# A change to a kernel

A Trainium2 kernel in raw Bass. Each change is traced through the code before it is run; then its result is given, and at the end why.

## The inputs

The reference program's inputs, by name, type and shape:

~~~text
x: float32 [6250, 96]
src: int32 [200000]
dst: int32 [200000]
edge_attr_32: float32 [200000, 32]
L0_gnn_W: float32 [96, 96]
L0_gnn_att_src: float32 [4, 24]
L0_gnn_att_dst: float32 [4, 24]
L0_gnn_gat_bias: float32 [96]
L0_gnn_proj_W: float32 [96, 96]
L0_gnn_proj_b: float32 [96]
L0_gnn_ln_g: float32 [96]
L0_gnn_ln_b: float32 [96]
L1_gnn_W1_msg: float32 [96, 96]
L1_gnn_W1_edge: float32 [32, 96]
L1_gnn_W1_root: float32 [96, 96]
L1_gnn_b1: float32 [96]
L1_gnn_W2_msg: float32 [96, 96]
L1_gnn_W2_edge: float32 [32, 96]
L1_gnn_W2_root: float32 [96, 96]
L1_gnn_b2: float32 [96]
L2_gnn_W1_l: float32 [96, 96]
L2_gnn_b1: float32 [96]
L2_gnn_W1_r: float32 [96, 96]
L2_gnn_W2_l: float32 [96, 96]
L2_gnn_b2: float32 [96]
L2_gnn_W2_r: float32 [96, 96]
L3_gnn_W1: float32 [96, 96]
L3_gnn_b1: float32 [96]
L3_gnn_W2: float32 [96, 96]
L3_gnn_b2: float32 [96]
L3_gnn_W3: float32 [96, 96]
L3_gnn_b3: float32 [96]
~~~

## The kernel

This version passes the check below. Parts that the changes do not touch are left out, as marked.

~~~python
from contextlib import ExitStack
import concourse.bass as bass
from concourse import mybir
P = 128
NODES = 6250
EDGES = 200000
DIM = 96
HEADS = 4
HDIM = DIM // HEADS
EDGE_DIM = 32
NB = -(-NODES // P)
NPAD = NB * P
LAST = NODES - (NB - 1) * P
GB = 7
NG = NB // GB
S = 8
T = -(-EDGES // (P * 2 * S)) * 2 * S
EPAD = P * T
ITERS = T // (2 * S)
SAMPLES = 7
RUN = T // SAMPLES
assert RUN * SAMPLES == T
# ... lines 23 to 41 left out
assert HALF == CS * 2 * ITERS and CHUNKS * CH == STEPS and CW == CH
# ... lines 43 to 52 left out
ATT, PROJ, MAX1, MAX2, MEAN1, MEAN2, GCN1, GCN2, GCN3 = range(9)
PHASE_COLS = [W0 + HEADS, DIM] + [2 * DIM] * 4 + [DIM] * 3
PASS_OF_PHASE = {ATT: 0, MAX1: 1, MAX2: 2, MEAN1: 3, MEAN2: 4, GCN1: 5, GCN2: 6, GCN3: 7}
GATHER_PASSES = 3
MAX_PASSES = (1, 2)
# ... lines 58 to 67 left out
def build(nc, x, src, dst, dst_before, src_tiles, dst_tiles, edge_attr, att_W, att_src, att_dst, gat_bias, proj_WT, proj_b, ln_g, ln_b,
# ... lines 69 to 73 left out
    def sem(name):
        return ctx.enter_context(nc.semaphore(name))
# ... lines 76 to 87 left out
    X = sb("X", [P, NB, DIM])
    CG = sb("CG", [P, 4 * S * W0 + NB * DIM])
# ... lines 90 to 189 left out
    E3, zself, mx, rden = small_G[:, 0:3], small_G[:, 3], small_G[:, 4], small_G[:, 5]
    stat = sb("stat", [P, 2, NB])
# ... lines 192 to 197 left out
    PREV = C[:, :, :].rearrange("p b d -> p (b d)")[:, T:2 * T].bitcast(I32)
    RAW = EG[:, 0:2 * TB_TILES * BF].bitcast(I32).rearrange("p (a c) -> p a c", a=2)
    RAW_T = BUF[:, 3 * T:3 * T + TB_TILES * BF].bitcast(I32)
    GK = EG[:, 0:(STEPS + 2) // 2].bitcast(F16)
    ROW_I = EG[0:1, 800:800 + 2 * STEPS].bitcast(I32).rearrange("p (a k) -> p a k", a=2)
    ROW_F = EG[0:1, 800 + STEPS:800 + 2 * STEPS]
    ROW_KEPT = EG[0:1, 800 + 2 * STEPS:800 + 2 * STEPS + STEPS // 2].bitcast(F16)
    TILE_PARTS = C[:, :, :].rearrange("p b d -> p (b d)")[:, 0:4 * TB_TILES * BF // 2].bitcast(BF16).rearrange(
        "p (a b h m) -> p a b h m", a=4, b=TB_TILES, h=2)
    hot0 = 4 * TB_TILES * BF // 2
    TILE_HOT = C[:, :, :].rearrange("p b d -> p (b d)")[:, hot0:hot0 + CH].bitcast(BF16).rearrange("p (s k) -> p s k", s=2)
    BEFORE = C[:, :, :].rearrange("p b d -> p (b d)")[:, hot0 + CH:hot0 + 2 * CH].bitcast(BF16).rearrange("p (s k) -> p s k", s=2)
    TK = C[:, :, :].rearrange("p b d -> p (b d)")[:, hot0 + 2 * CH:hot0 + 2 * CH + CH // 2].bitcast(F16)
    RUNS = EG[:, 0:2 * GB * RUN].bitcast(I32).rearrange("p (s j r) -> p s j r", s=2, j=GB)
    BELOW = EG[:, 2 * GB * RUN:3 * GB * RUN].rearrange("p (j r) -> p j r", j=GB)
    psX = ctx.enter_context(nc.psum_tensor("psX", [P, 1024], F32))
    psO = ctx.enter_context(nc.psum_tensor("psO", [P, 2048], F32))
    psA = ctx.enter_context(nc.psum_tensor("psA", [P, 512], F32))
    psB = ctx.enter_context(nc.psum_tensor("psB", [P, 512], F32))
    OUTG = psO[:, 0:GB * OUT_COLS].rearrange("p (j c) -> p j c", c=OUT_COLS)
    ETERM = psO[:, :].rearrange("p (s b c) -> p s b c", s=2, b=2)
    psM = [psA, psB, psX]
    STEP_PS = psO[:, :].rearrange("p (a k) -> p a k", a=4)[:, :, 0:CH]
    inputs_loaded = sem("inputs_loaded")
    pads_zeroed = sem("pads_zeroed")
    consts_made = sem("consts_made")
# ... lines 224 to 229 stand in the diff
    out_ready = sem("out_ready")
    out_used = sem("out_used")
    table_made = sem("table_made")
    table_stored = sem("table_stored")
    edges_loaded = sem("edges_loaded")
    beyond_ready = sem("beyond_ready")
    beyond_added = sem("beyond_added")
    runs_wanted = sem("runs_wanted")
    runs_loaded = [sem("runs_loaded0"), sem("runs_loaded1")]
    runs_read = sem("runs_read")
    starts_out = sem("starts_out")
    starts_stored = sem("starts_stored")
    ends_back = sem("ends_back")
    small_ready = sem("small_ready")
    small_done = sem("small_done")
    rows_out = sem("rows_out")
    ends_stored = sem("ends_stored")
    rowb_used = sem("rowb_used")
    rowb_loaded = sem("rowb_loaded")
    node_idx = sem("node_idx")
    starts_zeroed = sem("starts_zeroed")
    ad_made = sem("ad_made")
    ad_stored = sem("ad_stored")
    ad_scattered = sem("ad_scattered")
    ad_loaded = sem("ad_loaded")
# ... lines 255 to 300 left out
    sqrt_in = sem("sqrt_in")
    sqrt_done = sem("sqrt_done")
    end_gathered = [sem(f"end_gathered{g}") for g in range(NG)]
    end_free = sem("end_free")
    turn = {e: sem(f"turn_{e}") for e in ("pe", "act", "dve", "pool", "sp")}
    dve_step = sem("dve_step")
# ... lines 307 to 310 left out
    input_loads = [(X[:, 0:NB - 1, :], x[0:(NB - 1) * P, :].rearrange("(b p) d -> p b d", p=P)),
                   (X[0:LAST, NB - 1, :], x[(NB - 1) * P:NODES, :]),
# ... lines 313 to 317 left out
                   (WR[:, PROJ, 0:DIM], proj_WT),
                   (WR[:, MAX1, 0:DIM], m1_msg), (WR[:, MAX1, DIM:2 * DIM], m1_root),
                   (WR[:, MAX2, 0:DIM], m2_msg), (WR[:, MAX2, DIM:2 * DIM], m2_root),
                   (WE[:, 0, :], m1_edge), (WE[:, 1, :], m2_edge),
                   (WR[:, MEAN1, 0:DIM], s1_l), (WR[:, MEAN1, DIM:2 * DIM], s1_r),
                   (WR[:, MEAN2, 0:DIM], s2_l), (WR[:, MEAN2, DIM:2 * DIM], s2_r),
                   (WR[:, GCN1, 0:DIM], g1_W), (WR[:, GCN2, 0:DIM], g2_W), (WR[:, GCN3, 0:DIM], g3_W)]
# ... lines 325 to 330 left out
    def load_blocks(eng, name, n, exact16):
        half = slice(0, BLOCK // 2) if name == "sp" else slice(BLOCK // 2, BLOCK)
# ... lines 333 to 421 left out
    def _(sp):
# ... lines 423 to 444 left out
        def edge_pass(q):
# ... lines 446 to 468 left out
                    sp.sem_inc(turn["sp"], 1)
# ... lines 470 to 476 left out
            if q in MAX_PASSES:
                n0 = MAX_PASSES.index(q) * ITERS
                with sp.Fori(0, ITERS - 1) as i:
                    for s in range(2):
                        flush(i, s)
                        store(i, s)
                        sp.wait_ge(eterm_ready[s], i + (n0 + 1))
# ... lines 484 to 519 left out
        sp.wait_ge(end_free, GATHER_PASSES)
        for j in range(CS):
            sp.wait_ge(flushed[j], 16 + 16 * 2 * 2 * ITERS)
        load_blocks(sp, "sp", 0, True)
        sp.wait_ge(large_known, 1)
        flag = sp.value_load(large[0:1, 0:1], min_val=0, max_val=1)
        with sp.If(flag == 1):
            for m in range(2):
                if m:
                    sp.wait_ge(again_flushed, 16 * HALF + 16)
                sp.dma_start(STEP, step_cols[:, :, m * HALF:(m + 1) * HALF]).then_inc(again_steps_loaded, 16)
                sp.dma_start(ADDR, step_rows[:, m * HALF:(m + 1) * HALF]).then_inc(again_steps_loaded, 16)
                sp.wait_ge(again_steps_loaded, 32 * (m + 1))
                with sp.Fori(0, HALF) as k:
                    sp.wait_ge(again_acc, k + (m * HALF + 1))
                    sp.sem_inc(turn["sp"], 1)
                    row = sp.value_load(ADDR[0:1, bass.ds(k, 1)], min_val=0, max_val=TRASH + BG - 1)
                    sp.dma_start(counts[bass.ds(row, P, BG), :], ACC32).then_inc(again_flushed, 16)
            sp.wait_ge(again_flushed, 16 * STEPS + 16)
            with sp.Fori(0, NB) as b:
                sp.wait_ge(again_used, b + 1)
                sp.dma_start(CNT, blocks32[bass.ds(b, 1), :, :].rearrange("a p c -> (a p) c")).then_inc(again_loaded, 16)
            sp.wait_ge(again_used, NB + 1)
        for n in range(1, 8 - GATHER_PASSES):
            flag = sp.value_load(large[0:1, 0:1], min_val=0, max_val=1)
            with sp.If(flag == 0):
# ... lines 546 to 552 stand in the diff
    @block.tensor
    def _(pe):
        def node_phase(f):
            cols = PHASE_COLS[f]
            base = out_group_base(f, "rows")
            def transpose_group(g, j):
                pe.wait_ge(staged, g + (f * NG + 1))
                pe.sem_inc(turn["pe"], 1)
                for k in range(GB):
                    mm = pe.transpose(psX[0:DIM, k * P:(k + 1) * P],
                                      STG[:, (j * GB + k) * DIM:(j * GB + k + 1) * DIM], ident[:, :])
                mm.then_inc(transposed, 1)
            def multiply_group(g, j):
                pe.wait_ge(out_used, g + (base + 1))
                pe.sem_inc(turn["pe"], 1)
                for k in range(GB):
                    mm = pe.matmul(OUTG[:, k, 0:cols], XT[:, j, k * P:(k + 1) * P], WR[:, f, 0:cols], start=True, stop=True)
                mm.then_inc(out_ready, 1)
            transpose_group(0, 0)
            with pe.Fori(0, NG // 2) as i:
                for j in range(2):
                    pe.wait_ge(xt_copied, i * 2 + (f * NG + j + 1))
                    pe.sem_inc(turn["pe"], 1)
                    transpose_group(i * 2 + (j + 1), 1 - j)
                    multiply_group(i * 2 + j, j)
            pe.wait_ge(xt_copied, (f + 1) * NG)
            multiply_group(NG - 1, 0)
# ... lines 580 to 594 left out
        def edge_terms(q):
            m = MAX_PASSES.index(q)
            n0 = m * ITERS
            pe.wait_ge(out_used, out_group_base({1: MAX1, 2: MAX2}[q], "carry") + 1)
            with pe.Fori(0, ITERS) as i:
                for s in range(2):
                    pe.wait_ge(ea_loaded[s], i * 16 + 16 * (n0 + 1))
# ... lines 602 to 604 left out
                    for k in range(S):
                        mm = pe.matmul(ETERM[:, s, k // 4, (k % 4) * DIM:(k % 4 + 1) * DIM], EA[:, s, k, :],
                                       WE[:, n0 // ITERS, :], start=True, stop=True)
# ... lines 608 to 719 left out
        node_phase(ATT)
# ... lines 721 to 734 left out
        step_columns()
        carries(ATT, 0)
        node_phase(PROJ)
        for f in (MAX1, MAX2, MEAN1, MEAN2, GCN1, GCN2, GCN3):
            q = PASS_OF_PHASE[f]
            node_phase(f)
            if q in MAX_PASSES:
                edge_terms(q)
                carries(f, q)
            else:
                n = q - GATHER_PASSES
                if n == 0:
                    sum_by_counts(0, True)
                    small[0] += 1
                    pe.wait_ge(small_ready, small[0])
                    pe.transpose(psA[0:1, 0:P], most_all[:, :], ident[:, :]).then_inc(small_done, 1)
                    pe.wait_ge(large_known, 1)
                    flag = pe.value_load(large[0:1, 0:1], min_val=0, max_val=1)
                    with pe.If(flag == 1):
                        count_and_sum_again()
                else:
                    flag = pe.value_load(large[0:1, 0:1], min_val=0, max_val=1)
                    with pe.If(flag == 0):
                        sum_by_counts(n, True)
                    with pe.Else():
# ... lines 760 to 771 stand in the diff
                nc.scalar.copy(STG[:, g % 2 * GB * DIM:(g % 2 + 1) * GB * DIM].rearrange("p (j d) -> p j d", d=DIM),
                               rowsrc[:, g * GB:(g + 1) * GB, :]).then_inc(staged, 1)
            if f > 0:
                act.wait_ge(out_ready, base)
                act.sem_inc(turn["act"], 1)
            stage(0)
            stage(1)
            for g in range(NG):
                act.wait_ge(transposed, f * NG + g + 1)
# ... lines 781 to 786 stand in the diff
                else:
                    nc.scalar.copy(XT[:, g % 2, :], psX[0:DIM, 0:GB * P]).then_inc(xt_copied, 1)
                if g + 2 < NG:
                    stage(g + 2)
        def count_steps(m, i, s):
            act.wait_ge(counted, i * (2 * CS) + (m * HALF + s * CS + 1))
            act.sem_inc(turn["act"], 1)
            for j in range(CS):
                nc.scalar.activation(KI[:, j, :], ident[:, :], ACT.Copy,
                                     scale=STEP[:, 4, bass.ds(i * (2 * CS) + (s * CS + j), 1)]).then_inc(keep_ready, 1)
            for j in range(CS):
                act.wait_ge(counted, i * (2 * CS) + (m * HALF + s * CS + j + 2))
                act.sem_inc(turn["act"], 1)
                act.wait_ge(flushed[j], i * 32 + 16 * (m * 2 * ITERS + s + 1))
                act.sem_inc(turn["act"], 1)
                nc.scalar.copy(ACC[:, j, :], psM[j % 2][:, 0:CW]).then_inc(acc_ready, 1)
        def edge_pass(q):
            def weights(i, s):
                act.wait_ge(exp_in, i * 2 + (s + 1))
                nc.scalar.activation(EX[:, :, :, :], EX[:, :, :, :], ACT.Exp).then_inc(exp_done, 1)
            def next_indices(i, s, steps):
                act.wait_ge(gathered[s], i * (16 * S) + 16 * S * (q * ITERS + 1))
                act.sem_inc(turn["act"], 1)
                nc.scalar.copy(idx[:, s, :], SRC[:, steps]).then_inc(idx_ready[s], 1)
            if q in MAX_PASSES:
# ... lines 812 to 819 left out
            for s in range(2):
                if q == 0:
                    weights(ITERS - 1, s)
                else:
                    count_steps(MAX_PASSES.index(q), ITERS - 1, s)
                if q < GATHER_PASSES - 1:
                    next_indices(ITERS - 1, s, slice(s * S, (s + 1) * S))
        exps = [2 * ITERS]
        def exp(ap):
            exps[0] += 1
            act.wait_ge(exp_in, exps[0])
            nc.scalar.activation(ap, ap, ACT.Exp).then_inc(exp_done, 1)
        roots = [0]
        def root(ap):
            roots[0] += 1
            act.wait_ge(sqrt_in, roots[0])
            nc.scalar.activation(ap, ap, ACT.Sqrt).then_inc(sqrt_done, 1)
        act.wait_ge(edges_loaded, EDGES_LOADED)
        act.wait_ge(inputs_loaded, ALL_LOADED)
        for s in range(2):
            nc.scalar.copy(idx[:, s, :], SRC[:, s * S:(s + 1) * S]).then_inc(idx_ready[s], 1)
        node_phase(ATT)
        root(dis[:, :])
        for c in range(CHUNKS):
            act.wait_ge(stage_ready, c + 1)
            act.dma_start(step_cols[:, :, c * CH:(c + 1) * CH], STAGE[:, c % 2, :, :]).then_inc(stage_stored[c % 2], 16)
        act.wait_ge(step_row_ready, 1)
        act.dma_start(step_rows, ROW_I[:, 0, :]).then_inc(step_row_stored, 16)
# ... lines 848 to 860 stand in the diff
                n = PASS_OF_PHASE[f] - GATHER_PASSES
                if n == 0:
                    act.wait_ge(end_free, GATHER_PASSES)
                    for j in range(CS):
                        act.wait_ge(flushed[j], 16 + 16 * 2 * 2 * ITERS)
                    load_blocks(act, "act", 0, True)
                    act.wait_ge(large_known, 1)
                else:
                    flag = act.value_load(large[0:1, 0:1], min_val=0, max_val=1)
                    with act.If(flag == 0):
# ... lines 871 to 877 stand in the diff
        steps = [0, 0]
        def link(ins, behind=0):
            steps[0] += 1
            ins.then_inc(dve_step, 1)
            dve.wait_ge(dve_step, steps[1] + (steps[0] - behind))
        def per(v, n, w):
            return v.unsqueeze(2).broadcast_to([P, n, w])
        def row(j, n):
            return rows[:, j:j + 1, :].broadcast_to([P, n, DIM])
        tt = nc.vector.tensor_tensor
        ts = nc.vector.tensor_scalar
        stt = nc.vector.scalar_tensor_tensor
        nc.vector.memset(X[96:P, NB - 1, :], 0.0).then_inc(pads_zeroed, 1)
        link(nc.vector.memset(all_edges[:, :], float(EPAD)))
        link(nc.vector.memset(ones_b[:, :], 1.0))
        link(nc.vector.memset(zeros_b[:, :], 0.0))
        dve.wait_ge(consts_made, 5)
        dve.wait_ge(edges_loaded, EDGES_LOADED)
        link(nc.vector.tensor_copy(samples[:, :], DST[:, 0:T:RUN]))
        for j in range(SAMPLES):
            if j >= 2:
                dve.wait_ge(beyond_added, j - 1)
            ts(BEYOND[:, j % 2, :], NODE_IOTA, samples[:, j:j + 1], None, ALU.is_gt).then_inc(beyond_ready, 1)
        link(nc.vector.tensor_copy(iota16[:, :], NODE_IOTA[:, 0:CH]))
        link(nc.vector.memset(ones16[:, :], 1.0))
        link(nc.vector.tensor_copy(node_f[:, :], node_i[:, :]))
        dve.wait_ge(beyond_added, SAMPLES)
        link(ts(run_f[:, :], psA[:, 0:NB], -1.0, 0.0, ALU.add, ALU.max))
        link(nc.vector.tensor_copy(run_i[:, :], run_f[:, :]))
        dve.sem_inc(runs_wanted, 1)
        link(nc.vector.memset(H[:, :, :], 0.0))
        dve.sem_inc(filled, 1)
        link(nc.vector.memset(ones[:, :], 1.0))
        link(nc.vector.memset(onesrow[:, :], 0.0))
        link(nc.vector.memset(onesrow[:, HDIM:SW:HW], 1.0))
        link(nc.vector.memset(Rm[:, :, :], 0.0))
        link(nc.vector.tensor_copy(bound[:, 0:1], bound_i[:, :]))
        link(ts(bound[:, 1:2], bound[:, 0:1], float(T), None, ALU.add))
        dve.wait_ge(inputs_loaded, ALL_LOADED)
        link(nc.vector.memset(WR[:, ATT, HDIM:SW:HW], 0.0))
        for a in range(2):
            link(tt(attp[:, a, :].rearrange("k (h w) -> k h w", w=HDIM),
                    WR[:, ATT, 0:SW].rearrange("k (h w) -> k h w", w=HW)[:, :, 0:HDIM],
                    attv[:, a, :].rearrange("k (h w) -> k h w", w=HDIM), ALU.mult))
            link(nc.vector.reduce_sum(WR[:, ATT, SW + a * HEADS:SW + (a + 1) * HEADS],
                                      attp[:, a, :].rearrange("k (h w) -> k h w", w=HDIM), AX.X))
        dve.sem_inc(weights_made, 1)
        dve.sem_inc(out_used, 1)
        dve.sem_inc(rows_used[0], 1)
        dve.sem_inc(rows_used[1], 1)
        dve.sem_inc(block_seen, 3)
        dve.sem_inc(sums_used, 3)
        dve.sem_inc(sums_ready, 3)
        dve.sem_inc(counted, 1)
        dve.sem_inc(acc_ready, 2)
# ... lines 933 to 947 stand in the diff
            link(tt(V, V, stat[:, 0, here].unsqueeze(2).broadcast_to([P, GB, DIM]), ALU.subtract))
            link(tt(tmp, V, V, ALU.mult))
            link(nc.vector.reduce_sum(stat[:, 1, here], tmp, AX.X))
        def take_rows(f, g, here):
# ... lines 952 to 965 stand in the diff
                tt(R[:, here, :], OUTG[:, :, DIM:2 * DIM], row(b, GB), ALU.add).then_inc(out_used, 1)
# ... lines 967 to 973 stand in the diff
                dve.wait_ge(table_made, g + (PASS_OF_PHASE[f] * NG + 1))
                dve.sem_inc(out_used, 1)
                split(here, g)
# ... lines 977 to 987 stand in the diff
            if f in PASS_OF_PHASE:
                dve.wait_ge(table_made, (PASS_OF_PHASE[f] + 1) * NG)
            dve.wait_ge(out_used, out_group_base(f, "rows") + NG + 1)
        for g in range(NG):
            here = slice(g * GB, (g + 1) * GB)
            dve.wait_ge(out_ready, g + 1)
            tt(TB0[:, here, :], OUTG[:, :, 0:W0], onesrow[:, :].unsqueeze(1).broadcast_to([P, GB, W0]),
               ALU.add).then_inc(table_made, 1)
            ts(ADN[:, here, :], OUTG[:, :, W0:W0 + HEADS], 1.0, None, ALU.mult).then_inc(out_used, 1)
            dve.wait_ge(runs_loaded[g % 2], 16 * GB * (g // 2 + 1))
            link(tt(BELOW, RUNS[:, g % 2, :, :], node_f[:, here].unsqueeze(2).broadcast_to([P, GB, RUN]), ALU.is_lt))
            dve.sem_inc(runs_read, 1)
            link(nc.vector.reduce_sum(inner[:, here], BELOW, AX.X))
        dve.wait_ge(table_made, NG)
        dve.wait_ge(out_used, NG + 1)
        dve.sem_inc(ad_made, 1)
        def step_columns():
            known = slice(0, GROUPS // GB)
            link(nc.vector.memset(tile_ends[:, :, :], 8000.0))
            dve.wait_ge(ends8_loaded, 16)
            link(nc.vector.tensor_copy(ends8_i[known, 0, :], ends8[known, :]))
            link(ts(ends8_i[known, 0, :], ends8_i[known, 0, :], 8, None, ALU.logical_shift_right))
            link(tt(ends8_i[known, 0, :], ends8_i[known, 0, :], ends8_i[known, 1, :], ALU.add))
            for c in range(CHUNKS):
                link(ts(tile_ends[known, c, :], ends8_i[known, 0, :], -float(c * CH), None, ALU.add))
            dve.wait_ge(tiles_loaded, 32)
            link(ts(RAW_T, RAW[:, 0, :], 7, None, ALU.logical_shift_right))
            link(stt(RAW[:, 1, :], RAW[:, 1, :], float(NB), RAW_T, ALU.mult, ALU.add))
            for a, (raw, bits) in enumerate(((1, 0xFF), (1, 0xFF00), (1, 0xFF0000), (0, P - 1))):
                link(ts(RAW_T, RAW[:, raw, :], bits, None, ALU.bitwise_and))
# ... lines 1018 to 1021 left out
            for c in range(CHUNKS):
                group = GK[:, 1 + c * CH:1 + (c + 1) * CH]
                for col in range(GB):
# ... lines 1025 to 1027 left out
                    ts(BEFORE[:, n % 2, :], iota16[:, :], tile_ends[:, c, col:col + 1], None, ALU.is_ge).then_inc(before_ready, 1)
# ... lines 1029 to 1031 left out
                for b in tile_blocks(c):
                    if hots >= 2:
                        dve.wait_ge(hot_used, hots - 1)
                    ts(TILE_HOT[:, hots % 2, :], TK, node_f[:, b:b + 1], None, ALU.is_equal).then_inc(hot_ready, 1)
# ... lines 1036 to 1048 left out
            link(ts(ROW_I[:, 1, :], row, BG - 1, None, ALU.bitwise_and))
            link(ts(row, row, 4, 11, ALU.logical_shift_right, ALU.logical_shift_left))
# ... lines 1051 to 1067 left out
        link(ts(valid[:, :], degN[:, :], 1.0, None, ALU.min))
        link(stt(nf[:, :], valid[:, :], -float(2 * EPAD), startN[:, :], ALU.mult, ALU.add))
        link(ts(nf[:, :], nf[:, :], float(2 * EPAD), None, ALU.add))
        link(nc.vector.tensor_copy(dst0[:, :], DST[:, 0:1]))
        nc.vector.tensor_copy(start_i[:, :], nf[:, :]).then_inc(node_idx, 1)
        link(ts(lastf[:, :], ends[:, :], -1.0, 0.0, ALU.add, ALU.max))
        dve.sem_inc(rows_out, 1)
        dve.wait_ge(node_idx, 1)
        link(ts(nf[:, :], endN[:, :], -1.0, 0.0, ALU.add, ALU.max))
        link(nc.vector.tensor_copy(last_i[:, :], nf[:, :]))
        link(tt(same[:, :], DST, PREV, ALU.is_equal))
        link(nc.vector.tensor_reduce(whole[:, :], same[:, :], AX.X, ALU.min))
        link(ts(wdiag[:, :], ident[:, :], whole[:, 0:1], None, ALU.mult))
        dve.sem_inc(small_ready, 1)
        link(nc.vector.memset(same[:, 0:1], 0.0))
        link(ts(reset[:, :], same[:, :], -1.0, BIG, ALU.add, ALU.mult))
        dve.wait_ge(rowb_loaded, 16)
        link(ts(SEL16, ROWB, bound[:, 0:1], None, ALU.is_ge))
        link(stt(SEL16, ROWB, bound[:, 1:2], SEL16, ALU.is_lt, ALU.mult))
        dve.sem_inc(rowb_used, 1)
        link(ts(vpen[:, :], valid[:, :], -1.0, BIG, ALU.add, ALU.mult))
        link(ts(rcnt[:, :], degN[:, :], 1.0, None, ALU.max))
        link(nc.vector.reciprocal(rcnt[:, :], rcnt[:, :]))
        link(ts(dis[:, :], degN[:, :], 1.0, None, ALU.add))
        roots = [1]
        dve.sem_inc(sqrt_in, 1)
        dve.wait_ge(sqrt_done, 1)
        link(nc.vector.reciprocal(dis[:, :], dis[:, :]))
        dve.wait_ge(small_done, 3)
        link(nc.vector.tensor_copy(wrow[:, :], psA[0:W0, 0:P]))
        link(ts(wneg[:, :], wrow[:, :], -1.0, BIG, ALU.add, ALU.mult))
# ... lines 1099 to 1103 left out
        link(ts(cpen[:, :], psB[:, 0:NB], -1.0, BIG, ALU.add, ALU.mult))
# ... lines 1105 to 1118 left out
        def attention_pass():
            base = steps[0]
            with dve.Fori(0, ITERS) as i:
                for s in range(2):
                    here = bass.ds(i * (2 * S) + s * S, S)
                    steps[1] = i * (2 * ATT_LINKS)
# ... lines 1125 to 1150 left out
                assert steps[0] - base == 2 * ATT_LINKS
            steps[0] = base + 2 * ATT_LINKS * ITERS
            steps[1] = 0
        ATT_LINKS = 2 + HEADS + 3 + 2 + 1 + 2 * S
        def running_pass(q):
            base = steps[0]
# ... lines 1157 to 1164 left out
            with dve.Fori(0, ITERS) as i:
                for s in range(2):
                    dve.wait_ge(counted, i * (2 * CS) + (m * HALF + s * CS + 1))
                    dve.sem_inc(turn["dve"], 1)
                    for j in range(CS):
                        column = bass.ds(i * (2 * CS) + (s * CS + j), 1)
                        for a in range(2):
                            ts(RHS[:, j, a, :], iota16[:, :], STEP[:, a, column], None, ALU.is_equal).then_inc(onehot_ready, 1)
                            ts(LO[:, j, a, :], iota16[:, 0:P], STEP[:, 2 + a, column], None, ALU.is_equal).then_inc(onehot_ready, 1)
                    steps[1] = i * (2 * links)
# ... lines 1175 to 1179 left out
                    for h in range(2):
                        ks = slice(4 * h, 4 * h + 4)
# ... lines 1182 to 1188 left out
                assert steps[0] - base == 2 * links
            steps[0] = base + 2 * links * ITERS
            steps[1] = 0
# ... lines 1192 to 1198 left out
        def carries(f, q):
# ... lines 1200 to 1233 left out
            start = steps[0]
            with dve.Fori(0, NG) as g:
                steps[1] = g
# ... lines 1237 to 1239 left out
                if q == 0:
                    link(ts(CQ[:, here, :], OUTG[:, :, 0:W0], 1.0, None, ALU.mult))
# ... lines 1242 to 1245 left out
            steps[0] = start + (steps[0] - start) * NG
            steps[1] = 0
        def finish_maxima(f, q, g):
            here = slice(g * GB, (g + 1) * GB)
            part = EGW[:, here, :]
            dve.wait_ge(end_gathered[g], 16 * GB * (q + 1))
            link(tt(part, part, C[:, here, :], ALU.max))
            link(tt(part, part, per(valid[:, here], GB, DIM), ALU.mult))
            link(tt(part, part, R[:, here, :], ALU.add))
            if f == MAX1:
                link(stt(C[:, here, :], part, 0.01, part, ALU.mult, ALU.max))
                dve.sem_inc(rows_ready, 1)
            else:
                link(stt(part, part, 0.01, part, ALU.mult, ALU.max))
                link(tt(X[:, here, :], X[:, here, :], part, ALU.add))
                center(X[:, here, :], part, here)
        def finish_block(f, here):
            part = EGW[:, here, :]
            if f in (MEAN1, MEAN2):
                link(stt(part, part, rcnt[:, here], R[:, here, :], ALU.mult, ALU.add))
            else:
                link(tt(part, part, TBW[:, here, :], ALU.add))
                link(stt(part, part, dis[:, here], row({GCN1: B_G1, GCN2: B_G2, GCN3: B_G3}[f], 1), ALU.mult, ALU.add))
            if f in (MEAN1, GCN1, GCN2):
                link(ts(part, part, 0.0, None, ALU.max))
            else:
                link(tt(X[:, here, :], X[:, here, :], part, ALU.add))
                link(nc.vector.reduce_sum(stat[:, 0, here], X[:, here, :], AX.X))
                link(ts(stat[:, 0, here], stat[:, 0, here], 1.0 / DIM, None, ALU.mult))
                link(ts(X[:, here, :], X[:, here, :], stat[:, 0, here], None, ALU.subtract))
                link(tt(part, X[:, here, :], X[:, here, :], ALU.mult))
                link(nc.vector.reduce_sum(stat[:, 1, here], part, AX.X))
        def sum_of_parts(ps, into):
            return nc.vector.reduce_sum(into, ps[:, 0:3 * DIM].rearrange("p (a w) -> p w a", w=DIM), AX.X)
        def sum_by_counts(f, n):
# ... lines 1281 to 1296 left out
            base = steps[0]
            links = {MEAN1: 2, MEAN2: 7, GCN1: 3, GCN2: 3, GCN3: 8}[f]
            with dve.Fori(0, NB // 3) as i:
                for j in range(3):
                    steps[1] = i * (3 * links)
                    take_block(i, j, bass.ds(i * 3 + j, 1))
            assert steps[0] - base == 3 * links
            steps[0] = base + 3 * links * (NB // 3)
            steps[1] = 0
            take_block(NB // 3, 0, slice(NB - 1, NB))
            if n == 0:
                dve.wait_ge(block_seen, NB + 3)
                link(nc.vector.tensor_reduce(most_all[:, :], MOST, AX.X, ALU.max))
                small_sent()
                small_got()
                link(nc.vector.tensor_reduce(most_row[:, :], psA[0:1, 0:P], AX.X, ALU.max))
                link(ts(most_row[:, :], most_row[:, :], 256.0, None, ALU.is_ge))
# ... lines 1314 to 1317 left out
                with dve.If(flag == 1):
                    nc.vector.memset(ACC32, 0.0).then_inc(again_step, 1)
                    dve.wait_ge(again_step, 1)
                    for m in range(2):
                        dve.wait_ge(again_steps_loaded, 32 * (m + 1))
                        with dve.Fori(0, HALF) as k:
                            dve.wait_ge(again_flushed, k * 16 + 16 * (m * HALF + 1))
                            dve.sem_inc(turn["dve"], 1)
                            column = bass.ds(k, 1)
                            for a in range(2):
                                ts(RHS[:, 0, a, :], iota16[:, :], STEP[:, a, column], None, ALU.is_equal).then_inc(again_hot, 1)
                                ts(LO[:, 0, a, :], iota16[:, 0:P], STEP[:, 2 + a, column], None, ALU.is_equal).then_inc(again_hot, 1)
                            dve.wait_ge(again_counted, k + (m * HALF + 1))
                            dve.sem_inc(turn["dve"], 1)
                            stt(ACC32, ACC32, STEP[:, 4, column], psA[:, 0:CW], ALU.mult, ALU.add).then_inc(again_acc, 1)
                    dve.wait_ge(again_acc, STEPS)
                    dve.sem_inc(again_step, AGAIN_LINKS - 1)
                    dve.sem_inc(again_taken, 1)
                    with dve.Fori(0, NB) as b:
                        dve.wait_ge(again_used, b + 2)
                        dve.sem_inc(turn["dve"], 1)
                        part = EGW[:, bass.ds(b, 1), :]
                        here = bass.ds(b, 1)
                        sum_of_parts(psA, part.rearrange("p a w -> p (a w)")).then_inc(again_step, 1)
                        dve.wait_ge(again_step, b * AGAIN_LINKS + (AGAIN_LINKS + 1))
                        dve.sem_inc(turn["dve"], 1)
                        again(stt(part, part, rcnt[:, here], R[:, here, :], ALU.mult, ALU.add), b * AGAIN_LINKS + (AGAIN_LINKS + 2))
                        again(ts(part, part, 0.0, None, ALU.max), b * AGAIN_LINKS + (AGAIN_LINKS + 3))
                        dve.sem_inc(again_taken, 1)
        AGAIN_LINKS = 3
        def again(ins, count):
# ... lines 1349 to 1354 stand in the diff
            dve.sem_inc(sqrt_in, 1)
            dve.wait_ge(sqrt_done, roots[0])
            link(nc.vector.reciprocal(stat[:, 1, :], stat[:, 1, :]))
        def scale_x():
            inverse_deviations()
            for g in range(NG):
                here = slice(g * GB, (g + 1) * GB)
                link(tt(X[:, here, :], X[:, here, :], per(stat[:, 1, here], GB, DIM), ALU.mult))
                dve.sem_inc(rows_ready, 1)
        dve.sem_inc(end_free, 1)
        attention_pass()
        carries(ATT, 0)
# ... lines 1367 to 1374 stand in the diff
            link(tt(mx[:, here, :], mx[:, here, :], zself[:, here, :], ALU.max))
            link(tt(E3[:, 0, here, :], EG0[:, here, SW:W0], mx[:, here, :], ALU.subtract))
            link(tt(E3[:, 1, here, :], CQ[:, here, SW:W0], mx[:, here, :], ALU.subtract))
            link(tt(E3[:, 2, here, :], zself[:, here, :], mx[:, here, :], ALU.subtract))
            dve.sem_inc(exp_in, 1)
            dve.wait_ge(exp_done, 2 * ITERS + 3 + g)
            for j, V in enumerate((EG0, CQ, TB0)):
                Vh = V[:, here, 0:SW].rearrange("p b (h w) -> p b h w", w=HW)
                link(tt(Vh, Vh, E3[:, j, here, :].unsqueeze(3).broadcast_to([P, GB, HEADS, HW]), ALU.mult))
            link(tt(EG0[:, here, 0:SW], EG0[:, here, 0:SW], CQ[:, here, 0:SW], ALU.add))
            link(tt(EG0[:, here, 0:SW], EG0[:, here, 0:SW], TB0[:, here, 0:SW], ALU.add))
            link(nc.vector.reciprocal(rden[:, here, :], EG0[:, here, HDIM:SW:HW]))
# ... lines 1387 to 1421 stand in the diff
                    scale_x()
                else:
                    dve.sem_inc(rows_ready, NG)
    ctx.close()
_INS = ["x", "src", "dst", "dst_before", "src_tiles", "dst_tiles", "edge_attr", "L0_gnn_W", "L0_gnn_att_src", "L0_gnn_att_dst",
        "L0_gnn_gat_bias", "L0_gnn_proj_WT", "L0_gnn_proj_b", "L0_gnn_ln_g", "L0_gnn_ln_b",
        "L1_gnn_W1_msg", "L1_gnn_W1_edge", "L1_gnn_W1_root", "L1_gnn_b1",
        "L1_gnn_W2_msg", "L1_gnn_W2_edge", "L1_gnn_W2_root", "L1_gnn_b2",
        "L2_gnn_W1_l", "L2_gnn_b1", "L2_gnn_W1_r", "L2_gnn_W2_l", "L2_gnn_b2", "L2_gnn_W2_r",
        "L3_gnn_W1", "L3_gnn_b1", "L3_gnn_W2", "L3_gnn_b2", "L3_gnn_W3", "L3_gnn_b3"]
def kernel(**inputs):
    import numpy as _np
    import concourse.bacc as _bacc
    from concourse import mybir as _mybir
    from concourse.bass_utils import run_bass_kernel_spmd as _run
    src = _np.arange(-EDGES, EPAD - EDGES, dtype=_np.int32)
    src[:EDGES] = inputs["src"]
    dst = _np.full((EPAD + 1,), NODES, _np.int32)
    dst[1:EDGES + 1] = inputs["dst"]
    attr = _np.zeros((EPAD, EDGE_DIM), _np.float32)
    attr[:EDGES] = inputs["edge_attr_32"]
    laid = dict(inputs)
    tiles = _np.zeros((2, TB_TILES * P, BF), _np.int32)
    tiles[1] = NPAD + P
    tiles[0, :TILES] = src.reshape(TILES, BF)
# ... lines 1447 to 1463 left out
~~~

## The check

Each version is built for the chip and then run in the instruction-level simulator with its race detector on. The run must end, and the outputs must be finite and agree with the reference within bounds. A version can fail by a data race, a semaphore race, a deadlock, NaN or inf, wrong values, a read of memory that it has not written, or a refusal by the build. The simulator fills memory that was never written with NaN and refuses most reads of bytes that still belong to an earlier tile.

## Change 1, to the kernel above

~~~diff
--- before.py
+++ after.py
@@ -224,6 +224,7 @@
     filled = sem("filled")
     weights_made = sem("weights_made")
     rows_ready = sem("rows_ready")
+    attended = sem("attended")
     staged = sem("staged")
     transposed = sem("transposed")
     xt_copied = sem("xt_copied")
@@ -546,7 +547,7 @@
                 load_blocks(sp, "sp", n, True)
             with sp.Else():
                 load_blocks(sp, "sp", n, False)
-        sp.wait_ge(rows_ready, 9 * NG)
+        sp.wait_ge(rows_ready, 8 * NG)
         sp.dma_start(out[0:(NB - 1) * P, :].rearrange("(b p) d -> p b d", p=P), X[:, 0:NB - 1, :]).then_inc(out_stored, 16)
         sp.dma_start(out[(NB - 1) * P:NODES, :], X[0:LAST, NB - 1, :]).then_inc(out_stored, 16)
         sp.wait_ge(out_stored, 32)
@@ -760,12 +761,17 @@
                         sum_by_counts(n, False)
     @block.scalar
     def _(act):
-        def node_phase(f):
+        def node_phase(f, before_stage=None):
             rowsrc = X if f in (ATT, MAX1, MEAN1, GCN1) else C if f in (PROJ, MAX2) else EGW
             base = out_group_base(f, "rows")
             def stage(g):
-                if f > 0:
-                    act.wait_ge(rows_ready, (f - 1) * NG + g + 1)
+                if before_stage:
+                    before_stage(g)
+                if f == PROJ:
+                    act.wait_ge(attended, g + 1)
+                    act.sem_inc(turn["act"], 1)
+                elif f > PROJ:
+                    act.wait_ge(rows_ready, (f - 2) * NG + g + 1)
                     act.sem_inc(turn["act"], 1)
                 if g >= 2:
                     act.wait_ge(transposed, f * NG + g - 1)
@@ -781,6 +787,8 @@
                 if g >= 2:
                     act.wait_ge(out_ready, base + g - 1)
                     act.sem_inc(turn["act"], 1)
+                if before_stage and g + 2 >= NG:
+                    before_stage(g + 2)
                 if f == PROJ:
                     nc.scalar.activation(XT[:, g % 2, :], psX[0:DIM, 0:GB * P], ACT.Identity,
                                          bias=gbT[:, 0:1]).then_inc(xt_copied, 1)
@@ -848,13 +856,23 @@
         edge_pass(0)
         exp(QT[:, 1, :])
         exp(QT[:, 3, :])
-        for g in range(NG):
-            exp(E3[:, :, g * GB:(g + 1) * GB, :])
-        node_phase(PROJ)
-        root(stat[:, 1, :])
-        root(stat[:, 1, :])
+        def group_of(g):
+            return slice(g * GB, (g + 1) * GB)
+        def exps_and_roots(i):
+            if i - 3 in range(NG):
+                root(stat[:, 1, group_of(i - 3)])
+            if i - 4 in range(NG):
+                root(stat[:, 1, group_of(i - 4)])
+            if i < NG:
+                exp(E3[:, :, group_of(i), :])
+        def roots_of_rows(i):
+            if i < NG:
+                root(stat[:, 1, group_of(i)])
+        node_phase(PROJ, exps_and_roots)
+        exps_and_roots(NG + 2)
+        exps_and_roots(NG + 3)
         for f in (MAX1, MAX2, MEAN1, MEAN2, GCN1, GCN2, GCN3):
-            node_phase(f)
+            node_phase(f, roots_of_rows if f == MEAN1 else None)
             if PASS_OF_PHASE[f] < GATHER_PASSES:
                 edge_pass(PASS_OF_PHASE[f])
             else:
@@ -871,7 +889,7 @@
                         load_blocks(act, "act", n, True)
                     with act.Else():
                         load_blocks(act, "act", n, False)
-            if f in (MAX2, MEAN2, GCN3):
+            if f in (MEAN2, GCN3):
                 root(stat[:, 1, :])
     @block.vector
     def _(dve):
@@ -933,15 +951,17 @@
         dve.sem_inc(again_used, 1)
         dve.sem_inc(again_flushed, 16)
         SPLIT_LINKS = 2
-        PROJ_LINKS = 7
         def split(here, g):
-            n0 = steps[0]
-            steps[1] = g * SPLIT_LINKS
+            looped = g is not None
+            if looped:
+                n0 = steps[0]
+                steps[1] = g * SPLIT_LINKS
             rest = EGW[:, here, :]
             link(nc.vector.tensor_copy(PARTS[:, here, 0:DIM], TBW[:, here, :]))
             link(tt(rest, TBW[:, here, :], PARTS[:, here, 0:DIM], ALU.subtract))
             dve.sem_inc(rest_made, 1)
-            steps[0] = n0
+            if looped:
+                steps[0] = n0
         def center(V, tmp, here):
             link(nc.vector.reduce_sum(stat[:, 0, here], V, AX.X))
             link(ts(stat[:, 0, here], stat[:, 0, here], 1.0 / DIM, None, ALU.mult))
@@ -952,14 +972,10 @@
             dve.wait_ge(out_ready, g + (out_group_base(f, "rows") + 1))
             dve.sem_inc(turn["dve"], 1)
             if f == PROJ:
-                n0 = steps[0]
-                steps[1] = g * PROJ_LINKS
                 link(tt(C[:, here, :], OUTG[:, :, 0:DIM], X[:, here, :], ALU.add))
                 dve.sem_inc(out_used, 1)
                 link(tt(C[:, here, :], C[:, here, :], row(PB, GB), ALU.add))
                 center(C[:, here, :], EGW[:, here, :], here)
-                assert steps[0] == n0 + PROJ_LINKS
-                steps[0] = n0
             elif f in (MAX1, MAX2, MEAN1, MEAN2):
                 ts(TBW[:, here, :], OUTG[:, :, 0:DIM], 1.0, None, ALU.mult).then_inc(table_made, 1)
                 b = {MAX1: B_M1, MAX2: B_M2, MEAN1: B_S1, MEAN2: B_S2}[f]
@@ -967,7 +983,7 @@
                 if f in (MEAN1, MEAN2):
                     dve.wait_ge(table_made, g + (PASS_OF_PHASE[f] * NG + 1))
                     dve.sem_inc(turn["dve"], 1)
-                    split(here, g)
+                    split(here, g if f == MEAN2 else None)
             else:
                 tt(TBW[:, here, :], OUTG[:, :, 0:DIM], dis[:, here].unsqueeze(2).broadcast_to([P, GB, DIM]),
                    ALU.mult).then_inc(table_made, 1)
@@ -977,11 +993,8 @@
         def node_rows(f):
             with dve.Fori(0, NG) as g:
                 take_rows(f, g, bass.ds(g * GB, GB))
-            if f in (MEAN1, MEAN2, GCN1, GCN2, GCN3):
+            if f in (MEAN2, GCN1, GCN2, GCN3):
                 steps[0] += SPLIT_LINKS * NG
-                steps[1] = 0
-            if f == PROJ:
-                steps[0] += PROJ_LINKS * NG
                 steps[1] = 0
             rows_taken(f)
         def rows_taken(f):
@@ -1349,6 +1362,20 @@
             ins.then_inc(again_step, 1)
             dve.wait_ge(again_step, count)
             dve.sem_inc(turn["dve"], 1)
+        def group_of(g):
+            return slice(g * GB, (g + 1) * GB)
+        def variance_sent(here):
+            link(ts(stat[:, 1, here], stat[:, 1, here], 1.0 / DIM, 1e-5, ALU.mult, ALU.add))
+            roots[0] += 1
+            dve.sem_inc(sqrt_in, 1)
+            return roots[0]
+        def deviation_got(here, n):
+            dve.wait_ge(sqrt_done, n)
+            link(nc.vector.reciprocal(stat[:, 1, here], stat[:, 1, here]))
+        def scale_group(g):
+            here = group_of(g)
+            link(tt(X[:, here, :], X[:, here, :], per(stat[:, 1, here], GB, DIM), ALU.mult))
+            dve.sem_inc(rows_ready, 1)
         def inverse_deviations():
             link(ts(stat[:, 1, :], stat[:, 1, :], 1.0 / DIM, 1e-5, ALU.mult, ALU.add))
             roots[0] += 1
@@ -1367,8 +1394,8 @@
         link(tt(zself[:, :, :], TB0[:, :, SW:W0], ADN[:, :, :], ALU.add))
         link(stt(zself[:, :, :], zself[:, :, :], 0.2, zself[:, :, :], ALU.mult, ALU.max))
         link(tt(CQ[:, :, SW:W0], CQ[:, :, SW:W0], per(cpen[:, :], NB, HEADS), ALU.add))
-        for g in range(NG):
-            here = slice(g * GB, (g + 1) * GB)
+        def finish_attention(g):
+            here = group_of(g)
             dve.wait_ge(end_gathered[g], 16 * GB)
             link(tt(EG0[:, here, SW:W0], EG0[:, here, SW:W0], per(vpen[:, here], GB, HEADS), ALU.add))
             link(tt(mx[:, here, :], EG0[:, here, SW:W0], CQ[:, here, SW:W0], ALU.max))
@@ -1387,35 +1414,49 @@
             link(tt(C[:, here, :].rearrange("p b (h w) -> p b h w", w=HDIM),
                     EG0[:, here, 0:SW].rearrange("p b (h w) -> p b h w", w=HW)[:, :, :, 0:HDIM],
                     rden[:, here, :].unsqueeze(3).broadcast_to([P, GB, HEADS, HDIM]), ALU.mult))
-            dve.sem_inc(rows_ready, 1)
-        node_rows(PROJ)
-        inverse_deviations()
-        for g in range(NG):
-            here = slice(g * GB, (g + 1) * GB)
+            dve.sem_inc(attended, 1)
+        def normalize_attention(g):
+            here = group_of(g)
             rows_c = C[:, here, :]
             link(tt(rows_c, rows_c, per(stat[:, 1, here], GB, DIM), ALU.mult))
             link(tt(rows_c, rows_c, row(LG, GB), ALU.mult))
             link(tt(rows_c, rows_c, row(LB, GB), ALU.add))
             link(tt(X[:, here, :], X[:, here, :], rows_c, ALU.add))
             center(X[:, here, :], rows_c, here)
-        scale_x()
+        projected, normalized = {}, {}
+        for i in range(NG + 4):
+            if i < NG:
+                finish_attention(i)
+            if i - 2 in range(NG):
+                take_rows(PROJ, i - 2, group_of(i - 2))
+                projected[i - 2] = variance_sent(group_of(i - 2))
+            if i - 3 in range(NG):
+                deviation_got(group_of(i - 3), projected[i - 3])
+                normalize_attention(i - 3)
+                normalized[i - 3] = variance_sent(group_of(i - 3))
+            if i - 4 in range(NG):
+                deviation_got(group_of(i - 4), normalized[i - 4])
+                scale_group(i - 4)
+        rows_taken(PROJ)
         for f in (MAX1, MAX2, MEAN1, MEAN2, GCN1, GCN2, GCN3):
             q = PASS_OF_PHASE[f]
-            if f != MAX2:
+            if f not in (MAX2, MEAN1):
                 node_rows(f)
             if q < GATHER_PASSES:
                 running_pass(q)
                 carries(f, q)
-                for g in range(NG):
-                    finish_maxima(f, q, g)
-                    if f == MAX1 and g >= 2:
-                        take_rows(MAX2, g - 2, slice((g - 2) * GB, (g - 1) * GB))
-                if f == MAX1:
-                    for g in range(NG - 2, NG):
-                        take_rows(MAX2, g, slice(g * GB, (g + 1) * GB))
-                    rows_taken(MAX2)
-                else:
-                    scale_x()
+                sent = {}
+                for i in range(NG + 2):
+                    if i < NG:
+                        finish_maxima(f, q, i)
+                        if f == MAX2:
+                            sent[i] = variance_sent(group_of(i))
+                    if f == MAX2 and i - 1 in range(NG):
+                        deviation_got(group_of(i - 1), sent[i - 1])
+                        scale_group(i - 1)
+                    if i - 2 in range(NG):
+                        take_rows({MAX1: MAX2, MAX2: MEAN1}[f], i - 2, group_of(i - 2))
+                rows_taken({MAX1: MAX2, MAX2: MEAN1}[f])
             else:
                 sum_by_counts(f, q - GATHER_PASSES)
                 if f in (MEAN2, GCN3):
~~~

### Trace

1. The hunks in order:
 - New semaphore `attended`.
 - SP's `rows_ready` wait drops from `9 * NG` to `8 * NG`.
 - ACT `node_phase` gains `before_stage`. PROJ waits on `attended`, and later phases use `(f - 2) * NG`.
 - A tail call of `before_stage` for g = 5, 6.
 - Exps and square roots move inside `node_phase(PROJ)`, and MEAN1 gets per-group roots. MAX2 loses its whole-array root.
 - DVE `split` gets an unlooped form, and `PROJ_LINKS` goes.
 - `take_rows(PROJ)` is unrolled, and MEAN1 leaves `node_rows`.
 - New helpers are `variance_sent`, `deviation_got`, `scale_group`.
 - `finish_attention`, `take_rows(PROJ)` and `normalize_attention` are interleaved over EG0/EGW, CQ, C, X and stat.
 - MAX2's finish is interleaved with `take_rows(MEAN1)` over TBW, R, PARTS and EGW.

2. Constants: NB = 49, NG = 7, GB = 7, DIM = 96, HEADS = 4. HDIM is 24. `E3` and the 0:HDIM slices suggest HW = 25 and W0 = 104, but those definitions are left out.

3. Do the `rows_ready` counts agree? The attention groups now increment `attended` 7 times. PROJ's `scale_group` adds 7, so MAX1 waits for g+1. MAX1's `finish_maxima` adds 7, so MAX2 waits for 7+g+1. MAX2's `scale_group` adds 7, so MEAN1 waits for 14+g+1. MEAN1, MEAN2 and GCN1 to GCN3 add 35. The total is 56 = `8 * NG`. This closes for every printed wait.

4. Does the order of roots agree between the engines in PROJ? Call the first root of group g A(g) and the second N(g).
 - DVE sends A0 at i=2; A1, N0 at i=3; A2, N1 at i=4; and so on to A6, N5 at i=8; N6 at i=9.
 - ACT runs A0 at call 3; A1, N0 at call 4; A4, N3 at call 7; A5, N4 at call 8; A6, N5 at call 9; N6 at call 10.
 The sequences match. Both sides have counted one root for `dis` (`roots = [1]`; `root(dis[:, :])`). `deviation_got` waits for the count returned by its own send.

5. Exp counts: ACT has 2*ITERS+2 after the two QT calls, so group g is number 2*ITERS+3+g. That is what `finish_attention` waits for.

6. Can PROJ deadlock? First trips:
 - ACT `stage(0)` does exp 0, waits `attended` 1 and copies. `stage(1)` does the same for group 1.
 - PE does T0, ACT copies XT0, PE does T1 (staged 2) and M0.
 - ACT `stage(2)` needs exp 2 and `attended` 3. DVE gives both at i=2 before its `take_rows(PROJ, 0)`.
 - That take needs only M0, which is available. DVE then sends A0.
 - ACT g=1 copies XT1, and `stage(3)` runs A0, then exp 3. DVE at i=3 has sent exp 3, because of ACT's work `finish_attention(3)` waits only for that.

7. Middle trip: ACT in `stage(5)` (after XT3) needs A2, N1, exp 5.
 - A2 needs `take_rows(PROJ, 2)` and so M2. M2 follows T3, which needs staged 4 and xt_copied 3; both are done.
 - N1 comes at DVE i=4 after A1, which ACT ran in `stage(4)`. DVE then waits for N0, also run in `stage(4)`.
 - DVE i=5 starts with exp 5, which ACT reaches next. No cycle.

8. Last trips:
 - At g=5 ACT waits transposed 6 (T5: staged 6, xt_copied 5) and out_ready base+4 (M3), then runs call 7. A4 needs M4, which needs T5, xt_copied 5 and the `out_used` of `take_rows(PROJ, 3)`. N3 needs A3, run in `stage(6)`.
 - At g=6 call 8 runs A5. M5 needs T6, with staged 7 and xt_copied 6 present.
 - After XT6, M6 runs, then calls 9 and 10 follow. The tail closes.

9. Are the overlaid buffers safe in PROJ? If EG0 and EGW both start at EG's beginning, EG0 group k starts at float 728k and EGW group k ends at 672(k+1). `take_rows(PROJ, i-2)` writes EGW up to 672(i-1), while unread EG0 starts at 728(i+1). The write stays below it. C group i-2 is overwritten after `out_ready`, which follows its STG copy through staged, transposed, xt_copied and the matmul. X and stat are touched by group only.

10. ACT used to reach STG only after exp 6, and now writes STG and XT while CQ, TB0 and EG0 of later groups are live. Could STG or XT overlay them? Old ACT could already write STG while DVE was multiplying group 6 of EG0, CQ and TB0, so that group at least is disjoint. The placements are left out, so this remains a residual risk with no printed fault.

11. Link counts: `carries` ends with `steps[1] = 0`, so the unrolled takes use plain counts and need no `PROJ_LINKS`. `split(here, None)` lets steps[0] grow by 2 per group. Looped MEAN2 and GCN phases keep `steps[0] += SPLIT_LINKS * NG`. Consistent. Each DVE read of an earlier DVE result still has its wait: `link`, or a count such as `table_made` or `out_used`.

12. MEAN1 against MAX2's finish, for deadlock:
 - ACT `stage(0)` takes root 0 (sent at DVE i=0) and rows_ready 15 (i=1, after `deviation_got(0)`).
 - `stage(1)` takes root 1 and rows_ready 16 (i=2, before that trip's take). Then XT0, T1 and M0 let DVE take group 0.
 - Middle: DVE i=5 takes group 3. M3 needs T4 (staged 5) and XT3, both before ACT's wait in `stage(5)` for rows_ready 20, given at i=6.
 - Last: i=7 takes 5, whose M5 needs T6 (staged 7, from scale 6 in the same trip before the take). i=8 takes 6.
 No cycle. Calls 7 and 8 of `roots_of_rows` do nothing, so ACT makes 7 roots for 7 sends.

13. Data in that loop: `finish_maxima(i)` reads C[i], R[i], EGW[i], while the take writes TBW, R, PARTS and EGW of group i-2. `scale_group(i-1)` comes before it, and ACT stages X only after it. The `rest` in EGW[i-2] is not touched by later finishes, as each uses its own group.

14. Might PARTS lie over C? With three bf16 parts it takes 144 floats per block, so group k ends at 1008(k+1). Even with both starting at zero, at i=5 the write ends at 4032 and unread C group 6 starts at 4032. At i=4 it is 3024 against 3360. Safe in that worst aligned case; the actual placement is left out.

15. PSUM: finishing uses no PSUM, OUTG is handed over by `out_used` and `out_ready`, and psX by `xt_copied`. `rows_taken` still waits for base+NG+1. Operands keep their old dtypes and memories; root slices are [P, 7] SBUF. `attended` has one incrementing engine and ordered increments.

16. Weighing: semaphore counts, root order and both new pipelines close. The riskiest access is the early `take_rows(MEAN1, i - 2, ...)` writing PARTS and EGW under MAX2's finish, which the two-group lag `if i - 2 in range(NG)` covers. Unseen overlays of STG, XT and PARTS are what could still break it. The forecast is a pass.

Verdict before the run: it passes the check (chance of passing: 82 in 100).

### Result

The version passed the check. It also gave the right result on a Trainium2 chip.

## Why change 1 passed

A near version failed with a data race:

~~~text
RaceCondition: Single-core race (core 0)
WRITE(CG) without proper synchronization with prior op READ(CG) which is Activation instruction #437, but this WRITE is only synchronized with Activation instructions through #436.
Prior Instruction I-8367 : ACT TensorCopy wait:S[transposed]>=11 out=[dt.float32@STG_set+672:[[1344, 128], [1, 672]]] in=[dt.float32@CG_set+6688:[[8032, 128], [1, 672]]]  update:S[staged]++1
[cut]
~~~

From that version to this one:

~~~diff
--- before.py
+++ after.py
@@ -225,4 +225,5 @@
     weights_made = sem("weights_made")
     rows_ready = sem("rows_ready")
+    attended = sem("attended")
     staged = sem("staged")
     transposed = sem("transposed")
@@ -547,5 +548,5 @@
             with sp.Else():
                 load_blocks(sp, "sp", n, False)
-        sp.wait_ge(rows_ready, 9 * NG)
+        sp.wait_ge(rows_ready, 8 * NG)
         sp.dma_start(out[0:(NB - 1) * P, :].rearrange("(b p) d -> p b d", p=P), X[:, 0:NB - 1, :]).then_inc(out_stored, 16)
         sp.dma_start(out[(NB - 1) * P:NODES, :], X[0:LAST, NB - 1, :]).then_inc(out_stored, 16)
@@ -767,6 +768,9 @@
                 if before_stage:
                     before_stage(g)
-                if f > 0:
-                    act.wait_ge(rows_ready, (f - 1) * NG + g + 1)
+                if f == PROJ:
+                    act.wait_ge(attended, g + 1)
+                    act.sem_inc(turn["act"], 1)
+                elif f > PROJ:
+                    act.wait_ge(rows_ready, (f - 2) * NG + g + 1)
                     act.sem_inc(turn["act"], 1)
                 if g >= 2:
@@ -1411,5 +1415,5 @@
                     EG0[:, here, 0:SW].rearrange("p b (h w) -> p b h w", w=HW)[:, :, :, 0:HDIM],
                     rden[:, here, :].unsqueeze(3).broadcast_to([P, GB, HEADS, HDIM]), ALU.mult))
-            dve.sem_inc(rows_ready, 1)
+            dve.sem_inc(attended, 1)
         def normalize_attention(g):
             here = group_of(g)
~~~

The weak place is the interleaving of `finish_attention` with `scale_group`. At i = 4 vector has finished attention groups 0 to 4, then runs `scale_group(0)`. In the near version both added to `rows_ready`, making 5 + 1 = 6. ACT's PROJ `stage(5)` waited for `(f - 1) * NG + g + 1` = 6, so the scaling increment could release it before `finish_attention(5)` wrote group 5 of `C`.

The message fits. `transposed` >= 11 is 7 + g - 1, so g = 5. The input is offset 6688 with 672 elements and a row of 8032. Since 8032 - 49 * 96 = 3328 is where `C` begins, 3328 + 5 * 672 = 6688. The message does not name the write. It is likely the final multiply of `finish_attention(5)`, ordered after ACT #436 (likely exp 5) but not after copy #437. Exp 5 precedes that multiply, so it cannot protect the copy.

Here `act.wait_ge(attended, g + 1)` meets only `dve.sem_inc(attended, 1)`, issued after the linked `C` write. `rows_ready` starts with PROJ's scaling, hence `(f - 2) * NG`. The deciding rule comes from code and message: a counting wait proves one producer's progress only if no other producer's increment can fill it.

The trace in hindsight. The forecast was right. Steps 3 and 6 recount `attended` and `rows_ready` and give the correct waits. Step 15 adds that `attended` has one incrementing engine. None says why the counters were split: one shared engine also incremented the near version's `rows_ready`, yet that raced. Step 16 ranks the MEAN1 take as riskiest instead. Step 9 assumes where EG0 and EGW begin, step 10 leaves STG and XT placement open, and step 14 guesses the size of PARTS and its start relative to `C`. The pass shows no fault from those overlays in the simulated run, without confirming the assumed addresses. The separately reported correct chip result shows only that this version gave right values there.

To carry over. When serial phases sharing one counting semaphore are interleaved, recount each wait with the later phase's increments included. A single incrementing engine is not enough if two kinds of progress feed the count.
